# A change to a kernel

A Trainium2 kernel in raw Bass. Each change is traced through the code before it is run; then its result is given, and at the end why.

## The inputs

From the reference program:

~~~python
kernel_name = 'mk_decoder_preln_d1_seqx_r2_3ebc81'
~~~

The reference program's inputs, by name, type and shape:

~~~text
x: float32 [4, 2048, 512]
ctx_1024: float32 [4, 77, 512]
L0_attn_log_dt: float32 [64]
L0_attn_log_Lambda_real: float32 [64]
L0_attn_Lambda_imag: float32 [64]
L0_attn_V: complex64 [64, 64]
L0_attn_Vinv: complex64 [64, 64]
L0_xattn_Wq: float32 [512, 512]
L0_xattn_Wk: float32 [512, 512]
L0_xattn_Wv: float32 [512, 512]
L0_xattn_Wo: float32 [512, 512]
L0_ffn_W_exp: float32 [512, 2048]
L0_ffn_b_exp: float32 [2048]
L0_ffn_up_weights: float32 [11, 1024, 2, 2]
L0_ffn_up_bias: float32 [2048]
L0_ffn_down_weights: float32 [11, 1024, 2, 2]
L0_ffn_W_con: float32 [2048, 512]
L0_ffn_b_con: float32 [512]
L0_ffn_down_bias: float32 [512]
~~~

## The kernel

This version passes the check below. Parts that the changes do not touch are left out, as marked.

~~~python
import concourse.bass as bass
from concourse import mybir
from contextlib import ExitStack
import math
def decoder_layer(nc, x, ctxT, log_dt, log_re, lam_im, vt, vinv, wqT, wkT, wvT, woT, wexpT, bexp, upbias,
                  lo_up, lo_dn, hi_up, hi_dn, wcon, bcon, dbias, ident_in, out):
    F32, F32R, I32 = mybir.dt.float32, mybir.dt.float32r, mybir.dt.int32
    ALU = mybir.AluOpType
    ACT = mybir.ActivationFunctionType
    AX = mybir.AxisListType
    P = 128
    NB, S, D = x.shape
# ... lines 13 to 16 left out
    HD = D // NH
    KC = D // P
    HPC = P // HD
    CK = HPC * L
# ... lines 21 to 25 left out
    VW = [2 * HD, HPC * HD, HPC * HD]
    V_AT = [0, VW[0], VW[0] + VW[1], sum(VW)]
# ... lines 28 to 36 left out
    T = GT // P
    NG = NB * S // GT
# ... lines 39 to 82 left out
    ident = keep.put("ident", [P, P], F32)
# ... lines 84 to 198 left out
    X = r3.put("X", [P, 2 * T, D], F32)
# ... lines 200 to 210 left out
    xth, xtl = [t for _, t in sorted(xth, key=lambda v: v[0])], [t for _, t in sorted(xtl, key=lambda v: v[0])]
    U = nc.alloc_sbuf_tensor_at("U", [P, 4, GT], F32, offset=after_keep + 4 * T * D)
    before = spots[-1] + 8 * GT
# ... lines 214 to 229 left out
    G = [[nc.alloc_sbuf_tensor_at(f"G{q}_{c}", [P, GT], F32, offset=places[4 * c + q]) for c in range(HC)] for q in range(4)]
# ... lines 231 to 234 left out
    with ExitStack() as ctx:
        def sem(name):
            return ctx.enter_context(nc.semaphore(name))
        ps = ctx.enter_context(nc.psum_tensor("ps", [P, 8, 512], F32))
# ... lines 239 to 256 left out
        x_loaded, x1_stored = [sem(f"x_loaded{i}") for i in range(XS)], sem("x1_stored")
        ln_step, ln_var, ln_pow, ln_ready = sem("ln_step"), sem("ln_var"), sem("ln_pow"), sem("ln_ready")
        half_ready, xn1_ready = sem("half_ready"), sem("xn1_ready")
        t1_done, hi1_done, lo1_done = sem("t1_done"), sem("hi1_done"), sem("lo1_done")
        s5_done, x1_ready = sem("s5_done"), sem("x1_ready")
        x1_loaded, x2_stored = sem("x1_loaded"), sem("x2_stored")
        wq_loaded, wq_hi, wq_lo = sem("wq_loaded"), sem("wq_hi"), sem("wq_lo")
        wo_loaded, wo_hi, wo_lo = sem("wo_loaded"), sem("wo_hi"), sem("wo_lo")
        k_zero, v_zero, k_loaded, v_loaded = sem("k_zero"), sem("v_zero"), sem("k_loaded"), sem("v_loaded")
        p_zero = sem("p_zero")
        xn2_ready = sem("xn2_ready")
        pre_pe, pre_hi, pre_lo = sem("pre_pe"), sem("pre_hi"), sem("pre_lo")
        pe_slot, act_hi, dve_slot = sem("pe_slot"), sem("act_hi"), sem("dve_slot")
        s_done, top_ready, max_step, e_ready = sem("s_done"), sem("top_ready"), sem("max_step"), sem("e_ready")
        exp_ps, exp_done = sem("exp_ps"), sem("exp_done")
        sum_step, rinv_ready, p_ready = sem("sum_step"), sem("rinv_ready"), sem("p_ready")
        wc_loaded, wc_step, wc_ready = sem("wc_loaded"), sem("wc_step"), sem("wc_ready")
        wc_hi, wc_lo, wc_stored = sem("wc_hi"), sem("wc_lo"), sem("wc_stored")
        ob_loaded, ob_ready, out_stored = sem("ob_loaded"), sem("ob_ready"), sem("out_stored")
        x2_loaded = [sem(f"x2_loaded{i}") for i in range(2)]
        w_loaded = [sem(f"w_loaded{i}") for i in range(RING)]
        xn3_ready, x3_pe, x3_raw, x3_mix = sem("xn3_ready"), sem("x3_pe"), sem("x3_raw"), sem("x3_mix")
        x3_hi, x3_lo = sem("x3_hi"), sem("x3_lo")
        unit_done, first_copied, up_sum, gelu_done = sem("unit_done"), sem("first_copied"), sem("up_sum"), sem("gelu_done")
        mix_done, t1_mixed, t4_half, t4_mixed = sem("mix_done"), sem("t1_mixed"), sem("t4_half"), sem("t4_mixed")
        g_hi, g_lo = sem("g_hi"), sem("g_lo")
        xr_loaded, xr_ready, dn_sum, x_added, x_last = sem("xr_loaded"), sem("xr_ready"), sem("dn_sum"), sem("x_added"), sem("x_last")
        x_pre, last_half = sem("x_pre"), sem("last_half")
        LN_STEPS = 4
        HB = 2
        P_SLOT = {2: 0, 3: 4, 0: 14, 1: 21}
        O_SLOT = {2: 3, 3: 7, 0: 18, 1: 20}
        X_SLOT = (9, 11, 17, 19)
        V_SLOT = (8, 10, 12, 13)
        Q_SLOT = 24
        FIRST_X, FIRST_Q = (8, 9, 10, 11), (17, 24, 25, 27)
        x_slot = lambda g, c: X_SLOT[c] if g else FIRST_X[c]
        q_slot = lambda g, o: Q_SLOT + o if g else FIRST_Q[o]
        FIRST_SLOTS = FIRST_X + FIRST_Q + tuple(P_SLOT[t] + q for t in range(2) for q in range(3))
        SLOT_GROUP = [-1] * 3 + [-2] + [-1] * 3 + [-2] + [-1, 1, -1, 1, -1, -1] + [0] * 3 + [1, -1, 1, -1] + [0] * 3 + [1] * 4
        SLOTS, HI_SLOTS = 28, 24
        hi_slot = lambda n: n - sum(o < n for o in O_SLOT.values())
        A11, S2, A12, S3, S1, A22, S4 = range(PROD)
        B11, T2, B21, T3, T1, T4, B22 = range(PROD)
        Q11, Q12, Q21, Q22 = range(4)
        SPLIT_ORDER = (B11, T3, T2, B21, B22, T4, T1)
        FIRST_ORDER = (B11, B21, T3, T2, T1, T4, B22)
        MIX_BEFORE = {B11: 0, B21: 0, B22: 0, T3: 1, T2: 2, T4: 3, T1: 4}
        X_SOURCE = {B11: 0, T2: 0, T1: 0, T3: 1, T4: 1, B21: 2, B22: 3}
        UP_BANK = {A11: 0, S2: 1, S3: 2, A12: 0, S1: 3, A22: 2, S4: 3}
        DN_BANK = {A11: 0, S2: 2, S3: 4, A12: 0, S1: 2, A22: 4, S4: 2}
        UP_SUMS = SUM_U2, SUM_U3, SUM_22, SUM_21, SUM_12 = range(5)
        GELU_11, GELU_22, GELU_21, GELU_12 = range(4)
        DN_SUMS = DN_U2, DN_U3, DN_11, DN_22, DN_21, DN_12 = range(6)
        TURN_AT = 12
        FIRST_TURN = 0, 1, 4, 5, 2, 3, 6, 7
        X_MIX_AT = 24, 28, 32, 37
        X_HI_AT = 25, 27, 30, 33, 35, 38, 40
        X_LO_AT = 26, 30, 34, 39, 42, 46, 48
        DN_AT = 29, 35, 40, 44, 51, 55
        unit = lambda p, n: 2 * UNITS * p + n + 1
        up_unit = lambda p, c, j: unit(p, PROD * c + j)
        dn_unit = lambda p, e: unit(p, UNITS + e)
        summed = lambda p, c, i: 5 * HC * p + 5 * c + i + 1
        gelued = lambda p, c, i: 4 * HC * p + 4 * c + i + 1
        dn_summed = lambda p, i: 6 * p + i + 1
        copied = lambda p, c: (HC + 1) * p + c + 1
        mixed = lambda p, c, o: 2 * HC * p + 2 * c + (1 if o == T3 else 2)
        split = lambda p, e: UNITS * p + e + 1
        x_split = lambda p, o: PROD * p + (SPLIT_ORDER if p else FIRST_ORDER).index(o) + 1
        def after(eng, s, n):
            if not (isinstance(n, int) and n == 0):
                eng.wait_ge(s, n)
        class Link:
            def __init__(self, eng, s, n=0):
                self.eng, self.s, self.n = eng, s, n
            def __call__(self, ins, meanwhile=None):
# ... lines 334 to 338 left out
        class Slots:
# ... lines 340 to 343 left out
            def done(self, ins, n):
                ins.then_inc(self.s, n - self.last)
                self.last = n
# ... lines 347 to 351 left out
        for h in range(HPC):
# ... lines 353 to 358 left out
        assert [(h, c) for h, _, _, c, _ in pieces] == [(0, 0), (1, 0), (1, 1), (2, 1), (3, 1), (3, 2), (3, 2)]
        def split3(pe, bank, parts, first=True, last=True, go_on=False):
            n = 3 * len(parts)
            i = 0
            for ah, al, bh, bl in parts:
                for a, b in ((ah, bh), (ah, bl), (al, bh)):
                    mm = pe.matmul(bank, a, b, start=first and i == 0, stop=last and i == n - 1, skip_group_check=go_on)
# ... lines 366 to 370 left out
        assert sum(PER_GROUP) == PIECES and len(PER_GROUP) == NG
# ... lines 372 to 374 left out
        group_end = lambda g: sum(PER_GROUP[:g + 1])
# ... lines 376 to 382 left out
        def _(sp):
# ... lines 384 to 387 left out
            sp.dma_start(ident[:, :], ident_in).then_inc(ident_loaded, 16)
# ... lines 389 to 502 left out
            def store_x2(g):
                sp.wait_ge(dve_slot, SLOTS * g + O_SLOT[3] + 1)
# ... lines 505 to 600 left out
        def _(pool):
# ... lines 602 to 604 left out
            def low_paths(w, up, loaded, ready, stages=range(1, LOS)):
                pool.wait_ge(loaded, 16)
                for s in stages:
# ... lines 608 to 615 left out
                    ins = nc.gpsimd.tensor_tensor(new, new, old, ALU.mult)
# ... lines 617 to 713 left out
            def norm(g, has):
                if not has(0):
                    return
                if has(1):
# ... lines 718 to 722 left out
                for t in range(T):
# ... lines 724 to 726 left out
                    for f in range(KC):
                        mul = nc.gpsimd.tensor_tensor(e[:, f], e[:, f], r[:, f].unsqueeze(2).broadcast_to([P, HPC, L]), ALU.mult)
# ... lines 729 to 768 left out
        def _(act):
            A = nc.scalar.activation
            col = lambda k: sm[:, k:k + 1]
            act.wait_ge(s5_dve, 1)
            A(col(13), col(12), ACT.Sin)
            A(col(14), col(12), ACT.Sin, scale=0.5).then_inc(s5_act, 1)
            def apply_tile(xs, xn, t):
                return A(xn[:, t, :], xs[:, t, :], ACT.Identity, bias=nmr[:, t:t + 1], scale=rstd[:, t:t + 1])
# ... lines 777 to 780 left out
            def apply1(g, tiles=range(T)):
                act.wait_ge(ln_ready, g + 1)
                after(act, t1_done, KC * g)
                for t in tiles:
                    pairs = xn1[:, t // 2 * 2 * D:(t // 2 + 1) * 2 * D].rearrange("p (b t n) -> p t b n", t=2, n=HS)
                    A(pairs[:, t % 2], xa[:, xslot(g), t, :].rearrange("p (b n) -> p b n", n=HS), ACT.Identity,
                      bias=nmr[:, t:t + 1], scale=rstd[:, t:t + 1]).then_inc(xn1_ready, 1)
            def hi1_piece(g, c):
                act.wait_ge(t1_done, KC * g + c + 1)
                A(xt1h[:, g % 2, c, :], ps[:, c, :], ACT.Copy).then_inc(hi1_done, 1)
# ... lines 791 to 793 left out
            for f in range(KC):
                act.wait_ge(kv_pe, f + 1)
                A(kth[:, f, :], ps[:, 4 + f, 0:NB * L], ACT.Copy).then_inc(kv_hi, 1)
            act.wait_ge(r_zero, 1)
            for k in range(NB):
# ... lines 799 to 801 left out
                for h in range(min(2, NB - k)):
                    half = slice(h * HS, (h + 1) * HS)
                    hi = A(rh[half, (k + h) * HS:(k + h + 1) * HS], ps[half, k, 0:HS], ACT.Copy, scale=2.0)
# ... lines 805 to 807 left out
                if k < VT:
                    act.wait_ge(kv_pe, KC + k + 1)
                    A(vsh[0:v_rows[k], k, :], ps[0:v_rows[k], 4 + k, :], ACT.Copy).then_inc(kv_hi, 1)
# ... lines 811 to 813 left out
            def piece_back(n):
                act.wait_ge(piece_pe, n + 1)
                bank = ps[:, 6 + n % 2, :]
                after(act, stage_out[n % STAGES], 16 * (n // STAGES))
                rows = 1 if BL <= n < UH or BH <= n < DL else P
                ins = A(stage[n % STAGES][0:rows, :], bank[0:rows], ACT.Copy)
# ... lines 820 to 823 left out
            def hi_pre(out, n):
                act.wait_ge(pre_pe, n + 1)
                A(out, ps[:, n % KC, :], ACT.Copy).then_inc(pre_hi, 1)
            act.wait_ge(tup_ready, 1)
            act.wait_ge(tdn_ready, 1)
            for g in range(NG):
                for c in range(KC):
# ... lines 831 to 835 left out
                    if g == NG - 2 and c == 1:
                        act.wait_ge(wq_loaded, 16)
                        act.wait_ge(x1_stored, 16 * (NG - 4))
                        A(wqh[:, :, :], wq_raw[:, :, :], ACT.Copy, scale=SCALE).then_inc(wq_hi, 1)
# ... lines 840 to 847 left out
                hi_pre(woh[:, c, :], KC + c)
                if c == 1:
                    apply2(1)
            def apply3(g, a=0, b=T):
                act.wait_ge(ln_ready, 2 * NG + g + 1)
                xs = X[:, g % 2 * T:(g % 2 + 1) * T]
                for t in range(a, b):
                    ins = apply_tile(xs, xs, t)
                if b == T:
                    ins.then_inc(xn3_ready, 1)
            def raw_x(p, i, bank, to=None):
                act.wait_ge(x3_pe, 8 * p + i + 1)
                if p:
                    act.wait_ge(t1_mixed, HC * (p - 1) + i + 1)
                to = i if to is None else to
                A(rawx[:, to // 2, to % 2, :], ps[:, bank, :], ACT.Copy).then_inc(x3_raw, 1)
            def hi_x3(p, o):
                act.wait_ge(x3_raw, 8 * p + (8 if p or o not in (B11, B21) else 4))
                after(act, x3_mix, 4 * p + MIX_BEFORE[o])
                A(xth[o][:, :, :], rawx[:, X_SOURCE[o]], ACT.Copy).then_inc(x3_hi, 1)
            def high_weights(n):
                act.wait_ge(wc_ready, n + 1)
                A(wc_h[:, :, :], wc_s[:, :, :], ACT.Copy).then_inc(wc_hi, 1)
            def load_table(func):
                act.wait_ge(half_ready, 1)
                A(unused[:, :], mhalf[:, 0:1], func)
            load_table(ACT.Exp)
            his = Slots(act_hi, HI_SLOTS)
            def attn_act(g, has):
                his.start()
                def hi(out, n):
                    act.wait_ge(pe_slot, SLOTS * g + n + 1)
                    bank = ps[:, 4 + n % 4, :]
                    if len(out.shape) == 3:
                        bank = bank[0:out.shape[0]].rearrange("p (j n) -> p j n", j=4)
                    his.done(A(out, bank, ACT.Copy), hi_slot(n))
                def hi_p(t, d, qs=range(3)):
                    if has(d):
                        for q in qs:
                            part = (pth[:, 0:KC], pth[:, KC:2 * KC], pt2[0:KT])[q]
                            hi(part[:, :, t * P:(t + 1) * P], P_SLOT[t] + q)
                def hi_x(c):
                    if has(1):
                        hi(xt2h[:, c, :], x_slot(g, c))
                def hi_v(f):
                    if has(-1):
                        hi(aoh[:, f, :], V_SLOT[f])
                def hi_q(o):
                    if has(1):
                        hi(qh[:, o, :], q_slot(g, o))
                def exp(t):
                    if has(0):
                        act.wait_ge(top_ready, T * g + t + 1)
                        for h in range(HB, HPC):
                            for f in range(KC):
                                at, j = h * KC + f, f * HPC + h
                                e = A(es[t % 2][:, f, h * L:(h + 1) * L], ps[:, h, f * LP:f * LP + L], ACT.Exp,
                                      bias=rmax[:, t % 2, at:at + 1], accum_out=rsum[:, t % 2, j:j + 1])
                        e.then_inc(exp_ps, 1)
                        if t == 0:
                            hi_p(3, -1, range(2, 3))
                        act.wait_ge(e_ready, T * g + t + 1)
                        e = es[t % 2][:, :, 0:HB * L]
                        A(e, e, ACT.Exp).then_inc(exp_done, 1)
                if g == 0:
                    exp(0)
                    for c in range(KC):
                        hi_x(c)
                    exp(1)
                    act.wait_ge(upb_ready, 1)
                    for i, out in enumerate(stage_out):
                        act.wait_ge(out, stage_turns(PIECES, i))
                    act.wait_ge(p_zero, 1)
                    hi_p(0, 0)
# ... lines 922 to 936 stand in the diff
                        raw_x(0, i, i, FIRST_TURN[i])
                hi_p(3, -1, range(2 if has(0) else 3))
                exp(0)
                if has(1):
                    apply2(g + 1)
                if g == NG:
                    act.wait_ge(x2_stored, 16 * (NG - 2))
                    act.wait_ge(wc_stored, 32 * NG)
# ... lines 945 to 950 stand in the diff
                hi_v(1)
                hi_x(1)
                if g == NG:
                    apply3(1, 2, T)
                hi_v(2)
                hi_v(3)
                if 2 <= g < NG - 1:
                    high_weights(g)
                if g == NG:
                    hi_x3(0, B21)
                    for i in range(4, 8):
                        raw_x(0, i, i - 4, FIRST_TURN[i])
                    load_table(ACT.Gelu)
# ... lines 964 to 970 stand in the diff
                hi_x(3)
                hi_p(1, 0)
# ... lines 973 to 978 stand in the diff
                    act.wait_ge(x2_stored, 16 * NG)
                dst = G[q][c][:, :]
                A(dst, dst if src is None else src, ACT.Gelu, bias=up_b[:, chunk:chunk + 1]).then_inc(gelu_done, 1)
            def hi_g(p, e):
                o, c = divmod(e, HC)
                if o in (B11, B21, B22):
                    act.wait_ge(gelu_done, gelued(p, c, {B11: GELU_11, B21: GELU_21, B22: GELU_22}[o]))
                    src = G[{B11: Q11, B21: Q21, B22: Q22}[o]][c][:, :]
                elif o in (T2, T3):
                    act.wait_ge(mix_done, mixed(p, c, o))
                    src = G[Q12][c][:, :] if o == T3 else rawx[:, c // 2, c % 2, :]
                else:
                    act.wait_ge(t1_mixed if o == T1 else t4_mixed, HC * p + c + 1)
                    src = G[Q11 if o == T1 else Q21][c][:, :]
                if e >= GR:
                    act.wait_ge(unit_done, dn_unit(p, e - GR))
                elif p:
                    act.wait_ge(unit_done, unit(p, -1))
                A(gh[e % GR][:, :], src, ACT.Copy).then_inc(g_hi, 1)
            for p in range(NP):
                more = p < NP - 1
                for c in range(HC):
                    act.wait_ge(unit_done, up_unit(p, c, A11))
                    if c >= 2:
                        act.wait_ge(up_sum, summed(p, c - 2, SUM_12))
                    elif c:
                        after(act, x_last, p)
                    else:
                        after(act, x_added, 2 * p)
                    A(U[:, 2 - 2 * (c % 2)], ps[:, 4 * (c % 2) + UP_BANK[A11], :], ACT.Copy).then_inc(first_copied, 1)
                    act.wait_ge(unit_done, up_unit(p, c, A12))
                    gelu(p, c, Q11, GELU_11, c, ps[:, 4 * (c % 2) + UP_BANK[A12], :])
# ... lines 1011 to 1021 left out
                for e in range(GR, UNITS):
# ... lines 1023 to 1025 left out
                    if e == HC - 1 + GR:
                        act.wait_ge(unit_done, dn_unit(p, HC - 1))
                        act.wait_ge(up_sum, summed(p, HC - 1, SUM_12))
                        A(U[:, 0:2], ps[:, DN_BANK[A11]:DN_BANK[A11] + 2, :], ACT.Copy).then_inc(first_copied, 1)
# ... lines 1030 to 1035 left out
        def _(dve):
# ... lines 1037 to 1039 left out
            def exp(k, w, to):
                x, n, r, p, two = (sm[:, j:j + w] for j in (k, 20, 22, 24, 26))
                link(V.tensor_scalar(x, x, EXP_MAX, -EXP_MAX, ALU.min, ALU.max))
                link(V.tensor_scalar(n, x, 1.0 / math.log(2.0), MAGIC, ALU.mult, ALU.add))
                link(V.tensor_scalar(n, n, MAGIC, None, ALU.subtract))
                V.tensor_scalar(two.bitcast(I32), n, 127.0, 2.0 ** 23, ALU.add, ALU.mult)
                link(V.scalar_tensor_tensor(r, n, -LN2_HI, x, ALU.mult, ALU.add))
                link(V.scalar_tensor_tensor(r, n, -LN2_LO, r, ALU.mult, ALU.add))
                link(V.tensor_scalar(p, r, EXP_SERIES[0], None, ALU.mult))
                for c in EXP_SERIES[1:]:
                    link(V.scalar_tensor_tensor(p, p, c, r, ALU.add, ALU.mult))
                link(V.scalar_tensor_tensor(sm[:, to:to + w], p, 1.0, two, ALU.add, ALU.mult))
            dve.wait_ge(s5_loaded, 80)
            exp(0, 2, 3)
# ... lines 1054 to 1061 left out
            exp(5, 1, 6)
# ... lines 1063 to 1103 left out
            def bit_masks():
                dve.wait_ge(ident_loaded, 16)
                V.tensor_reduce(same[:, :], ident[:, :].rearrange("p (c l) -> p l c", l=LG), AX.X, ALU.add)
                for b in range(HIS):
                    cols = ident[:, :].rearrange("p (a v r) -> p v a r", v=2, r=LG << b)
# ... lines 1109 to 1142 left out
            def spread2(g, tiles):
                if tiles[0] == 0:
                    dve.wait_ge(x1_loaded, 16 * g + 16)
                ins = spread(x1[:, g % 4], tiles)
                if tiles[-1] == T - 1:
                    ins.then_inc(ln_step, 1)
# ... lines 1149 to 1153 left out
            for g in range(NG):
# ... lines 1155 to 1173 left out
                if g == NG - 2:
                    dve.wait_ge(wq_hi, 1)
                    V.scalar_tensor_tensor(wql[:, :, :], wq_raw[:, :, :], SCALE, raw(wqh[:, :, :]), ALU.mult, ALU.subtract).then_inc(wq_lo, 1)
                    spread2(0, range(T))
                    moments2(0)
            spread2(1, range(T))
# ... lines 1180 to 1183 left out
                dve.wait_ge(x2_loaded[g % 2], 16 * (g // 2) + 16)
                spread(X[:, g % 2 * T:(g % 2 + 1) * T], range(T)).then_inc(ln_step, 1)
            def mix_weights(n):
                link = Link(dve, wc_step, 2 * n)
                two = lambda o, a, b, op: V.tensor_tensor(wc_s[:, o], wc_s[:, a], wc_s[:, b], op)
                dve.wait_ge(wc_loaded, 32 * (n + 1))
                link(two(S1, S3, A22, ALU.add))
                two(S3, A11, S3, ALU.subtract)
                link(two(S2, S1, A11, ALU.subtract))
                two(S4, A12, S2, ALU.subtract)
                V.tensor_scalar(wc_s[:, A22], wc_s[:, A22], -1.0, None, ALU.mult).then_inc(wc_ready, 1)
            def low_weights(n, part):
                dve.wait_ge(wc_hi, n + 1)
                ops = slice(0, 4) if part == 0 else slice(4, PROD)
                sub(wc_s[:, ops], wc_s[:, ops], wc_h[:, ops]).then_inc(wc_lo, 1)
            def mix_x(p, i):
                rx = lambda o, a, b, op: V.tensor_tensor(rawx[:, o], rawx[:, a], rawx[:, b], op).then_inc(x3_mix, 1)
                dve.wait_ge(x3_raw, 8 * p + 8)
                if i == 0:
                    rx(1, 3, 1, ALU.subtract)
                    return
                dve.wait_ge(x3_mix, 4 * p + i)
                dve.wait_ge(x3_lo, x_split(p, (B11, T3, T2)[i - 1]))
                if i == 1:
                    rx(0, 1, 0, ALU.add)
                elif i == 2:
                    rx(1, 0, 2, ALU.subtract)
                else:
                    rx(0, 3, 0, ALU.subtract)
            def lo_x3(p, o):
                dve.wait_ge(x3_hi, x_split(p, o))
                sub(xtl[o][:, :, :], rawx[:, X_SOURCE[o]], xth[o][:, :, :]).then_inc(x3_lo, 1)
            los = Slots(dve_slot, SLOTS)
            def attn_dve(g, has):
                los.start()
                def lo(out, hi, n):
                    dve.wait_ge(act_hi, HI_SLOTS * g + hi_slot(n) + 1)
                    bank = ps[:, 4 + n % 4, :]
                    if len(out.shape) == 3:
                        bank = bank[0:out.shape[0]].rearrange("p (j n) -> p j n", j=4)
                    los.done(sub(out, bank, hi), n)
                def lo_p(t, d):
                    if has(d):
                        for q, part, high in ((0, ptl[:, 0:KC], pth[:, 0:KC]), (1, ptl[:, KC:2 * KC], pth[:, KC:2 * KC]),
                                              (2, pt2[KB:KB + KT], pt2[0:KT])):
                            tok = slice(t * P, (t + 1) * P)
                            lo(part[:, :, tok], high[:, :, tok], P_SLOT[t] + q)
                def lo_x(c):
                    if has(1):
                        lo(xt2l[:, c, :], xt2h[:, c, :], x_slot(g, c))
                def lo_v(f):
                    if has(-1):
                        lo(aol[:, f, :], aoh[:, f, :], V_SLOT[f])
                def lo_q(o):
                    if has(1):
                        lo(ql[:, o, :], qh[:, o, :], q_slot(g, o))
                def residual(t, d):
                    if has(d):
                        dve.wait_ge(pe_slot, SLOTS * g + O_SLOT[t] + 1)
                        xs = x1[:, (g + d + 4) % 4, t, :]
                        los.done(V.tensor_tensor(xs, xs, ps[:, 4 + O_SLOT[t] % 4, :], ALU.add), O_SLOT[t])
                def shift(t):
                    if not has(0):
                        return
                    n = T * g + t
                    sc = ps[:, 0:HPC, 0:KC * LP].rearrange("p h (f k) -> p h f k", k=LP)[:, :, :, 0:L]
                    mx = rmax[:, t % 2, :].rearrange("p (h f) -> p h f", f=KC)
                    dve.wait_ge(s_done, n + 1)
                    V.tensor_reduce(mx[:, HB:], sc[:, HB:], AX.X, ALU.max, negate=True).then_inc(top_ready, 1)
                    V.tensor_reduce(mx[:, 0:HB], sc[:, 0:HB], AX.X, ALU.max).then_inc(max_step, 1)
                    dve.wait_ge(max_step, n + 1)
                    V.tensor_tensor(es[t % 2][:, :, 0:HB * L].rearrange("p f (h k) -> p h f k", k=L), sc[:, 0:HB],
                                    mx[:, 0:HB].unsqueeze(3).broadcast_to([P, HB, KC, L]), ALU.subtract).then_inc(e_ready, 1)
                def sums(t):
                    if not has(0):
                        return
                    n = T * g + t
                    dve.wait_ge(exp_done, n + 1)
                    V.tensor_reduce(rsum[:, t % 2, :].rearrange("p (f h) -> p f h", f=KC)[:, :, 0:HB],
                                    es[t % 2][:, :, 0:HB * L].rearrange("p f (h k) -> p f h k", k=L), AX.X, ALU.add).then_inc(sum_step, 1)
                    dve.wait_ge(sum_step, n + 1)
                    dve.wait_ge(exp_ps, n + 1)
# ... lines 1266 to 1290 stand in the diff
                    moments2(g + 1)
                residual(2, -2)
                if g == NG:
                    spread3(1)
                if g == NG + 1:
                    mix_x(0, 3)
# ... lines 1297 to 1305 stand in the diff
                    spread3(0)
                sums(0)
                if g == NG:
                    moments(2 * NG + 1)
                residual(3, -2)
                if g == NG:
                    lo_x3(0, B11)
                if g == NG + 1:
# ... lines 1314 to 1324 stand in the diff
                lo_v(1)
                lo_x(1)
                lo_v(2)
                lo_v(3)
                if g == NG:
# ... lines 1330 to 1336 stand in the diff
                    moments(2 * NG)
                lo_x(2)
                residual(0, -1)
                if g == NG - 1:
                    low_weights(g, 0)
                if g == NG:
                    mix_x(0, 1)
                    lo_x3(0, T3)
                    lo_x3(0, T2)
                sums(2)
                if g == NG - 1:
                    low_weights(g, 1)
                lo_x(3)
                residual(1, -1)
                if g == NG:
                    mix_x(0, 2)
                if g == NG - 1:
                    shift(3)
# ... lines 1355 to 1361 stand in the diff
                    low_weights(g, 0)
                sums(3)
                if 0 <= g < NG - 1:
# ... lines 1365 to 1371 stand in the diff
            add = lambda o, a, b: V.tensor_tensor(o, a, b, ALU.add)
            def lo_g(p, e):
                o, c = divmod(e, HC)
                src = {B11: G[Q11], B21: G[Q21], B22: G[Q22], T3: G[Q12], T1: G[Q11], T4: G[Q21]}
                src = rawx[:, c // 2, c % 2, :] if o == T2 else src[o][c][:, :]
                dve.wait_ge(g_hi, split(p, e))
                sub(gl[e % GR][:, :], src, gh[e % GR][:, :]).then_inc(g_lo, 1)
            def last_adds(p):
                xs = X[:, T:2 * T, 0:HW]
                dve.wait_ge(xr_ready, 2 * p + 2)
                add(xs, xs, U[:, 0:2].rearrange("p a (t n) -> p (a t) n", n=HW)).then_inc(x_pre, 1)
                dve.wait_ge(x_pre, 1)
                for h in range(2):
                    if h == 0:
                        dve.wait_ge(last_half, 1)
                    else:
                        dve.wait_ge(unit_done, unit(p, 2 * UNITS - 1))
                    xs = X[:, T + 2 * h:T + 2 * h + 2, 0:HW]
                    add(xs, xs, ps[:, DN_BANK[S4] + h, :].rearrange("p (t n) -> p t n", n=HW)).then_inc(x_last, 1)
            def dn_add(p, i):
                two = lambda b: ps[:, b:b + 2, :]
                if p == NP - 1 and i == DN_12:
                    dve.wait_ge(dn_sum, dn_summed(p, DN_21))
                    last_adds(p)
                    return
                dve.wait_ge(unit_done, dn_unit(p, HC * {DN_U2: S2, DN_U3: S3, DN_22: S1, DN_11: A12, DN_21: A22, DN_12: S4}[i] + HC - 1))
                u2, u3 = U[:, 0:2], U[:, 2:4]
                if i == DN_U2:
                    dve.wait_ge(first_copied, copied(p, HC))
                    ins = add(u2, two(DN_BANK[S2]), u2)
                elif i == DN_U3:
                    dve.wait_ge(dn_sum, dn_summed(p, DN_U2))
# ... lines 1404 to 1505 left out
        def _(pe):
            def two(bank, a, b, c, d):
                pe.matmul(bank, a, b, start=True, stop=False)
                return pe.matmul(bank, c, d, start=False, stop=True)
# ... lines 1510 to 1537 left out
            def t1(g):
                for h in range(2):
                    pe.wait_ge(xn1_ready, T * g + 2 * h + 2)
                    for b in range(2 * KC):
# ... lines 1542 to 1544 left out
                        mm = pe.transpose(ps[:, c, at:at + P], xn1[:, (h * 2 * KC + b) * P:(h * 2 * KC + b + 1) * P], ident[:, :])
# ... lines 1546 to 1560 left out
            def piece(n):
                after(pe, piece_act, max(n - 1, 0))
                bank = ps[:, 6 + n % 2, :]
                if n < BL:
# ... lines 1565 to 1569 left out
                    mm = pe.matmul(bank, tup[:, c * P:(c + 1) * P], xu[:, c, :], start=True, stop=True)
                elif n < UH:
                    if n == BL:
                        pe.wait_ge(bias_loaded, 32)
                    for i in range(4):
                        c = 4 * (n - BL) + i
                        mm = pe.matmul(bank[0:1, i * P:(i + 1) * P], be[:, c:c + 1], tup[:, c * P:(c + 1) * P], start=True, stop=True)
                elif n < DH:
# ... lines 1578 to 1582 left out
                    for i in range(KC):
                        cols = slice(i * P, (i + 1) * P)
                        mm = pe.matmul(bank[:, cols], xg[:, j, cols], mq[0][:, j, :], start=True, stop=True)
                elif n < BH:
# ... lines 1587 to 1591 left out
                    mm = pe.matmul(bank, mq[1][:, j, :], yg[:, j, :], start=True, stop=True)
                elif n < DL:
                    if n == BH:
                        pe.wait_ge(bg_loaded, 16)
                    for i in range(4):
                        j = 4 * (n - BH) + i
                        mm = pe.matmul(bank[0:1, i * P:(i + 1) * P], bg[:, j:j + 1], mq[0][:, j, :], start=True, stop=True)
                else:
# ... lines 1600 to 1604 left out
                    mm = pe.matmul(bank, tdn[:, c * P:(c + 1) * P], yd[:, c, :], start=True, stop=True)
                mm.then_inc(piece_pe, 1)
            def turn2(bank, c):
                for t in range(T):
                    mm = pe.transpose(bank[:, t * P:(t + 1) * P], xn2[:, t, c * P:(c + 1) * P], ident[:, :])
                return mm
            def query(bank, o):
                cols = slice(o * P, (o + 1) * P)
                return split3(pe, bank, [(wqh[:, k, cols], wql[:, k, cols], xt2h[:, k, :], xt2l[:, k, :]) for k in range(KC)])
# ... lines 1614 to 1635 left out
            def turn3(p, i, bank):
                pe.wait_ge(xn3_ready, 2 * p + (2 if p else 1 + i // 2 % 2))
                grp, f = i // 2 % 2, i // 4 * 2 + i % 2
                for t in range(T):
                    mm = pe.transpose(ps[:, bank, t * P:(t + 1) * P], X[:, grp * T + t, f * P:(f + 1) * P], ident[:, :])
                mm.then_inc(x3_pe, 1)
            slots = Slots(pe_slot, SLOTS)
            def attn_pe(g, has):
                slots.start()
                def bank(n):
# ... lines 1646 to 1652 left out
                def scores(t):
                    if not has(0):
# ... lines 1655 to 1666 left out
                    for f in range(KC):
                        cols = slice(f * LP, (f + 1) * LP)
                        for i, (q, k) in enumerate(((q_hi, kh), (q_hi, kl), (q_lo, kh))):
                            for h in range(HPC):
# ... lines 1671 to 1673 left out
                def turn_p(t, d):
                    if not has(d):
                        return
                    pe.wait_ge(p_ready, T * g + T * d + t + 1)
                    for q in range(3):
                        b = bank(P_SLOT[t] + q)
                        for j in range(4):
                            keys = es[t % 2][:, j, q * P:min(q * P + P, CKP)]
                            mm = pe.transpose(b[0:keys.shape[1], j * P:(j + 1) * P], keys, ident[:, :])
                        slots.done(mm, P_SLOT[t] + q)
                def turn_x(c):
                    if not has(1):
                        return
                    if c == 0:
                        pe.wait_ge(xn2_ready, g + 2)
                    slots.done(turn2(bank(x_slot(g, c)), c), x_slot(g, c))
                def values(f):
                    if not has(-1):
                        return
                    if f == 0:
                        pe.wait_ge(dve_slot, SLOTS * g + P_SLOT[3] + 3)
                        pe.wait_ge(v_loaded, (g + GB - 1) // GB * 16 * 2 * len(pieces))
                    b = bank(V_SLOT[f])
                    passes = [(c, v, pt[:, KC * c + f, :]) for c in (1, 0) for v, pt in ((vh, pth), (vh, ptl), (vl, pth))]
                    passes[3:3] = [(2, v, pt2[:, f, :]) for v in (vh, vl)]
                    passes.append(passes.pop(1))
                    for i, (c, v, pt) in enumerate(passes):
                        mm = pe.matmul(b[0:VW[c]], v[:, f, V_AT[c]:V_AT[c + 1]], pt,
                                       start=(i == 0), stop=(i == len(passes) - 1))
                    slots.done(mm, V_SLOT[f])
                def project(t, d):
                    if not has(d):
                        return
                    if t == 0:
                        pe.wait_ge(dve_slot, SLOTS * g + V_SLOT[-1] + 1)
                        pe.wait_ge(wo_lo, 1)
                    tok = slice(t * P, (t + 1) * P)
                    slots.done(split3(pe, bank(O_SLOT[t]), [(aoh[:, f, tok], aol[:, f, tok], woh[:, f, :], wol[:, f, :])
                                                            for f in range(KC)]), O_SLOT[t])
                def turn_q(os):
                    if has(1):
# ... lines 1715 to 1725 stand in the diff
                    turn_p(1, 0)
                    scores(3)
                    turn_q(range(1, KC))
                    return
                turn_p(2, -1)
                project(2, -2)
                if g == NG:
                    pe.wait_ge(e_ready, T * NG)
                    pe.wait_ge(exp_ps, T * NG)
                    for i in range(4):
                        turn3(0, FIRST_TURN[i], i)
# ... lines 1737 to 1742 stand in the diff
                values(1)
                turn_x(1)
                values(2)
                values(3)
                if g == NG:
                    for i in range(4):
                        pe.wait_ge(x3_raw, i + 1)
                        turn3(0, FIRST_TURN[4 + i], i)
                turn_p(0, 0)
                scores(2)
                turn_x(2)
                project(0, -1)
                turn_x(3)
                project(1, -1)
                turn_p(1, 0)
                scores(3)
                turn_q(range(KC))
            attn_loop(pe, attn_pe)
            def weights(p, n):
                b = n // WB
                if n % WB == 0:
                    pe.wait_ge(w_loaded[b % RING], 16 * ((UNITS * p + b) // RING + 1))
                w = ring[:, b % RING, n % WB]
                return w[:, 0], w[:, 1]
            def up(p, c, j):
                wh, wl = weights(p, PROD * c + j)
                if c == 0:
                    pe.wait_ge(x3_lo, x_split(p, j))
                if j == A12:
                    pe.wait_ge(first_copied, copied(p, c))
                elif j == A22:
                    pe.wait_ge(up_sum, summed(p, c, SUM_U3))
# ... lines 1775 to 1781 left out
                elif p == 0:
                    if c == 0:
                        pe.wait_ge(x3_raw, 8)
                    else:
                        pe.wait_ge(dve_slot, SLOTS * (NG + 1) + O_SLOT[3] + 1)
# ... lines 1787 to 1792 left out
                bank = ps[:, 4 * (c % 2) + UP_BANK[j], :]
                split3(pe, bank, [(wh[:, k * P:(k + 1) * P], wl[:, k * P:(k + 1) * P], xth[j][:, k, :], xtl[j][:, k, :]) for k in range(2)],
# ... lines 1795 to 1852 left out
    return np.concatenate(out, axis=1)
# ... lines 1854 to 1898 left out
~~~

## The check

Each version is built for the chip and then run in the instruction-level simulator with its race detector on. The run must end, and the outputs must be finite and agree with the reference within bounds. A version can fail by a data race, a semaphore race, a deadlock, NaN or inf, wrong values, a read of memory that it has not written, or a refusal by the build. The simulator fills memory that was never written with NaN and refuses most reads of bytes that still belong to an earlier tile.

## Change 1, to the kernel above

~~~diff
--- before.py
+++ after.py
@@ -922,15 +922,15 @@
                     exp(2)
                     hi_q(0)
                     hi_p(1, 0)
+                    exp(3)
                     hi_q(1)
-                    exp(3)
                     hi_q(2)
                     hi_q(3)
-                    high_weights(0)
+                    return
+                hi_p(2, -1)
+                if g == 1:
                     act.wait_ge(wo_loaded, 16)
                     A(woh[:, :, :], wo_raw[:, :, :], ACT.Copy).then_inc(wo_hi, 1)
-                    return
-                hi_p(2, -1)
                 if g == NG:
                     apply3(0)
                     for i in range(4):
@@ -945,6 +945,8 @@
                     hi_x3(0, B11)
                 hi_v(0)
                 hi_x(0)
+                if g == 1:
+                    high_weights(0)
                 if g == NG:
                     apply3(1, 0, 2)
                 exp(1)
@@ -964,7 +966,7 @@
                     for o in FIRST_ORDER[2:]:
                         hi_x3(0, o)
                 hi_p(0, 0)
-                if g in (1, NG - 1):
+                if g == NG - 1:
                     high_weights(g)
                 hi_x(2)
                 exp(2)
@@ -973,6 +975,8 @@
                 exp(3)
                 for o in range(KC):
                     hi_q(o)
+                    if g == 1 and o == 0:
+                        high_weights(1)
             attn_loop(act, attn_act)
             def gelu(p, c, q, i, chunk, src=None):
                 if p == 0 and c == HC - 2 and i == 0:
@@ -1266,25 +1270,27 @@
                     V.reciprocal(rinv[:, t % 2, :], rsum[:, t % 2, :]).then_inc(rinv_ready, 1)
                 if g == 0:
                     shift(0)
+                    spread2(2, range(0, 2))
                     sums(0)
                     shift(1)
                     for c in range(KC):
                         lo_x(c)
                     sums(1)
+                    spread2(2, range(2, T))
                     shift(2)
                     for i, out in enumerate(stage_out):
                         dve.wait_ge(out, stage_turns(PIECES, i))
                     dve.wait_ge(p_zero, 1)
                     lo_p(0, 0)
-                    mix_weights(0)
                     sums(2)
+                    shift(3)
                     lo_q(0)
                     lo_p(1, 0)
-                    shift(3)
+                    sums(3)
                     lo_q(1)
                     lo_q(2)
+                    mix_weights(0)
                     lo_q(3)
-                    sums(3)
                     return
                 lo_p(2, -1)
                 if has(1) and g > 1:
@@ -1297,9 +1303,6 @@
                     lo_x3(0, T1)
                 shift(0)
                 if g == 1:
-                    low_weights(0, 0)
-                    low_weights(0, 1)
-                    spread2(2, range(T))
                     moments2(2)
                 lo_p(3, -1)
                 if g == NG - 1:
@@ -1314,11 +1317,11 @@
                     lo_x3(0, T4)
                     lo_x3(0, B22)
                 shift(1)
+                lo_v(0)
+                lo_x(0)
                 if g == 1:
                     dve.wait_ge(wo_hi, 1)
                     sub(wol[:, :, :], wo_raw[:, :, :], woh[:, :, :]).then_inc(wo_lo, 1)
-                lo_v(0)
-                lo_x(0)
                 if 2 <= g < NG:
                     mix_weights(g)
                 sums(1)
@@ -1330,7 +1333,8 @@
                     lo_x3(0, B21)
                     mix_x(0, 0)
                 if g == 1:
-                    mix_weights(g)
+                    low_weights(0, 0)
+                    low_weights(0, 1)
                 lo_p(0, 0)
                 shift(2)
                 if g == NG - 1:
@@ -1355,7 +1359,9 @@
                 lo_p(1, 0)
                 if not (g == NG - 1):
                     shift(3)
-                if has(2):
+                if g == 1:
+                    mix_weights(g)
+                if has(2) and g > 1:
                     spread2(g + 2, range(0, 3))
                 lo_q(0)
                 if 0 <= g < NG - 1:
@@ -1365,7 +1371,7 @@
                     low_weights(g, 1)
                 lo_q(1)
                 if has(2):
-                    spread2(g + 2, range(3, T))
+                    spread2(g + 2, range(3 if g > 1 else 0, T))
                 lo_q(2)
                 lo_q(3)
             attn_loop(dve, attn_dve)
@@ -1715,11 +1721,16 @@
                         pe.wait_ge(dve_slot, SLOTS * g + x_slot(g, 3) + 1)
                         for o in os:
                             slots.done(query(bank(q_slot(g, o)), o), q_slot(g, o))
+                def keep_clock(n):
+                    for _ in range(n):
+                        pe.matmul(ps[:, HPC - 1, 3 * P:4 * P], ident[:, :], ident[:, :], start=True, stop=True)
                 if g == 0:
                     scores(0)
                     for c in range(KC):
                         turn_x(c)
+                    keep_clock(4)
                     scores(1)
+                    keep_clock(13)
                     turn_p(0, 0)
                     scores(2)
                     turn_q(range(1))
@@ -1737,6 +1748,8 @@
                 scores(0)
                 turn_p(3, -1)
                 project(3, -2)
+                if g == 1:
+                    keep_clock(7)
                 scores(1)
                 values(0)
                 turn_x(0)
~~~

### Trace

1. The diff, in order.
 - ACT g=0: `exp(3)` moves ahead of `hi_q(1)`; `high_weights(0)` and the `woh` copy leave for g=1.
 - ACT g=1: the `woh` copy follows `hi_p(2, -1)`, `high_weights(0)` follows `hi_x(0)`, and `high_weights(1)` follows `hi_q(0)`.
 - DVE g=0: `spread2(2, ...)` arrives in two parts; `shift(3)` moves ahead of `lo_q(0)` and `lo_p(1, 0)`; `sums(3)` moves ahead of `lo_q(1)`; `mix_weights(0)` goes behind `lo_q(2)`.
 - DVE g=1: `spread2(2)` leaves, the `wol` subtraction follows `lo_x(0)`, `low_weights(0, ...)` moves behind `sums(1)`, `mix_weights(1)` follows `shift(3)`, and `spread2(3)` is done whole after `lo_q(1)`.
 - PE: `keep_clock` is new, with 4 and 13 matmuls in g=0 and 7 in g=1, all into `ps[:, HPC - 1, 3 * P:4 * P]`. The PE order of scores and turns stays.

2. ACT at g=0. The printed order is now `hi_q(0)`, `hi_p(1, 0)`, `exp(3)`, `hi_q(1)`, `hi_q(2)`, `hi_q(3)`. `exp(3)` waits for `top_ready` at 4, which the DVE's `shift(3)` raises. `hi_q(0)` waits for `pe_slot` at 18 (slot 17). `hi_p(1, 0)` waits at 22, 23 and 24 (slots 21 to 23). The ACT order is consistent with a PE that issues slot 17, slots 21 to 23, then `scores(3)`.

3. ACT at g=1, weights. `high_weights(0)` waits for `wc_ready` at 1, raised by `mix_weights(0)` near the end of DVE's g=0. `low_weights(0, 0)` waits for `wc_hi` at 1, raised after ACT's `hi_x(0)`. DVE has passed `lo_x(0)` by then, so those two engines show no cycle. `mix_weights(1)` precedes `lo_q(0)`, and ACT's `high_weights(1)` follows `hi_q(0)`, which needs only PE slot 24. The loads and stores of `wc_s` and `wc_h` are in left-out lines, so their order cannot be settled.

4. The `wo` split. `woh` is copied after `wait_ge(wo_loaded, 16)`; DVE waits for `wo_hi` at 1; PE waits for `wo_lo` at 1 in `project(0, -1)`, after `values(3)`. DVE subtracts after `lo_v(0)` and `lo_x(0)`, which need `values(0)` and `turn_x(0)`, both ahead of that project. The chain goes forward.

5. `spread2(2, range(0, 2))` waits for `x1_loaded` at 48; the load itself is left out. `ln_step` is raised once, by the part whose last tile is T - 1, so its total is unchanged. `moments2(2)` stays in g=1, behind it.

6. DVE at g=0, hand run of the end. Before: `sums(2)`, `lo_q(0)`, `lo_p(1, 0)`, `shift(3)`. After: `sums(2)`, `shift(3)`, `lo_q(0)`, `lo_p(1, 0)`, `sums(3)`. Can `shift(3)` run before `lo_q(0)`? It does `dve.wait_ge(s_done, n + 1)` with n = 3, so it needs `s_done` at 4, the fourth `scores`.

7. PE at g=0. After `scores(2)` come `turn_q(range(1))`, `turn_p(1, 0)`, `scores(3)`, `turn_q(range(1, KC))`. The slots are `FIRST_Q[0]` = 17 for q(0) and `P_SLOT[1]` = 21, 22, 23 for the probabilities. The bank used by the readers is `4 + n % 4`: slot 17 is bank 5, slot 21 is bank 5, slot 22 is bank 6, slot 23 is bank 7. So the first write of `turn_p(1, 0)` reuses the bank holding q(0).

8. What releases bank 5? The last reader of slot 17 is DVE's `lo_q(0)`: `los.done(sub(out, bank, hi), n)`, which raises `dve_slot` past 17. The body of `bank(n)` is left out. Could the passing kernel have ordered this another way? `turn_p` itself prints only `pe.wait_ge(p_ready, T * g + T * d + t + 1)`, here 2. That value belongs to tile 1, whose `rinv` comes from `sums(1)`, ahead of `lo_q(0)` on DVE in the old order as well, so it orders nothing about slot 17. The ACT read `hi_q(0)` also precedes the DVE read. A race-free old kernel therefore needs the wait on DVE's release inside `bank(21)`.

9. Closing the chain. DVE stands in `shift(3)` waiting for `s_done` at 4. PE reaches that only through `scores(3)`, after `turn_p(1, 0)`. PE stands at `bank(21)` until slot 17 is released. That release is `lo_q(0)`, which follows `shift(3)` on DVE. ACT cannot break it: `hi_q(0)` completes, then `hi_p(1, 0)` waits for slot 21. The Trainium skill's PSUM page gives the VectorE queue as strict FIFO, so `lo_q(0)` cannot overtake. The cycle is closed on every schedule. Were there no release wait, slot 21 would overwrite a bank that DVE has not read.

10. `sums(3)` before `lo_q(1)` needs `exp_done` at 4, from ACT's `exp(3)`, now ahead of `hi_q(1)`. By itself that pair agrees; the stall occurs before it.

11. `keep_clock`. Operands are `ident[:, :]` twice, fp32 in SBUF, 128 by 128 into 128 fp32 columns of one bank: legal shapes. `ident` has already been used by PE transposes. `start=True` clears bank 3's bits, but the call falls between whole `scores` groups, so no sum is broken.

12. Is bank 3 idle then? `keep_clock(4)` comes after `scores(0)` and four `turn_x`, before whatever `scores(1)` waits for. DVE's `shift(0)` reads `sc[:, HB:]`, banks 2 and 3, and ACT's `exp(0)` reads `ps[:, h]` for h = 2, 3. `turn_x` waits for `xn2_ready`, from `apply2(1)` done earlier, and its slots 8 to 11 are four separate banks, so none of these wait for those reads. The Trainium skill's PSUM page says a TensorE write and another engine's read in the same bank and quadrant collide even at disjoint columns. The definition of `LP` is left out, so whether columns 384 to 511 also overlap the score bytes is open. This is an unordered bank access on the printed lines; whether the detector counts by bank or by bytes is not settled by them, and the columns look chosen to miss the scores.

13. Weighing. The bank 3 access is a real hazard, met early, but its report depends on the granularity of the check. The cycle of steps 6 to 9 depends on no timing: `shift(3)` waits for `scores(3)`, `scores(3)` follows slot 21, slot 21 needs slot 17's bank back, and that bank is released only behind `shift(3)`. The forecast is a hang in g=0, with a race report on bank 3 as the second possibility.

Verdict before the run: it deadlocks (chance of passing: 4 in 100).

### Result

The version failed with a data race.

~~~text
PsumBankConflict: PSUM bank conflict (core 0): DVE READ(ps) and the earlier PE WRITE(ps) both use PSUM bank 3, partitions 0-31, and nothing orders them: the earlier instruction is PE instruction #1346 and engine DVE is only synchronized with PE instructions through #1328.
Prior Instruction I-15043 :  PE Matmult out=[dt.float32@ps_set+1920:[[4096, 128], [1, 128]]] in=[dt.float32@ident_49_set:[[128, 128], [1, 128]], dt.float32@ident_49_set:[[128, 128], [1, 128]]] start_tensor_calc=True stop_tensor_calc=True tile_size=(128, 128) tile_position=(0, 0) 
Current Instruction I-8225 : DVE TensorReduce wait:S[s_done]>=1 out=[dt.float32@rmax_61_set+8:[[32, 128], [1, 8]]] in=[dt.float32@ps_set+1024:[[4096, 128], [512, 2], [78, 4], [1, 77]]] op=AluOpType.max axis=AxisListType.X negate=True  update:S[top_ready]++1
~~~

## Trying a fix

Step 12: PE #1346 is `keep_clock` in bank 3, offset 1920 (column 384); DVE's `shift(0)` reads banks 2 and 3 from 1024, synchronized only through PE #1328. `exp_ps` covers both readers, since `exp` waits for `top_ready`. Steps 6 to 9's cycle also needs mending.

~~~diff
--- before.py
+++ after.py
@@ -1284,7 +1284,7 @@
                     lo_p(0, 0)
                     sums(2)
-                    shift(3)
                     lo_q(0)
                     lo_p(1, 0)
+                    shift(3)
                     sums(3)
                     lo_q(1)
@@ -1722,5 +1722,6 @@
                         for o in os:
                             slots.done(query(bank(q_slot(g, o)), o), q_slot(g, o))
-                def keep_clock(n):
+                def keep_clock(n, tiles):
+                    pe.wait_ge(exp_ps, tiles)
                     for _ in range(n):
                         pe.matmul(ps[:, HPC - 1, 3 * P:4 * P], ident[:, :], ident[:, :], start=True, stop=True)
@@ -1729,7 +1730,7 @@
                     for c in range(KC):
                         turn_x(c)
-                    keep_clock(4)
+                    keep_clock(4, 1)
                     scores(1)
-                    keep_clock(13)
+                    keep_clock(13, 2)
                     turn_p(0, 0)
                     scores(2)
@@ -1750,5 +1751,5 @@
                 project(3, -2)
                 if g == 1:
-                    keep_clock(7)
+                    keep_clock(7, T * g + 1)
                 scores(1)
                 values(0)
~~~

Each `keep_clock` call now follows the last read of bank 3 by the tile before it, and the next readers follow a later `scores`. The waits at 1, 2 and T * g + 1 need only scores and turns already issued, so they add no cycle. `shift(3)` behind `lo_p(1, 0)` lets PE reach `scores(3)`. The remaining risk is in the left-out loads: `x1_loaded` at 48 and the order of the `wc_s` transfers around the moved weight steps. Chance of passing: 70 in 100.

The patched version passed the check.

The run confirms the patched version, which was not run on a chip. The `exp_ps` waits cure the bank fault; `turn_p(0, 0)` now also waits for the PSUM reads of `exp(1)`, and the filler matmuls can no longer run during the bank 3 reads that they follow. The move of `shift(3)` was not tested alone and gives up its place ahead of `lo_q(0)` and `lo_p(1, 0)`. The waits need more than "only scores and turns": `exp(1)` follows `spread2(2, range(0, 2))`, hence `x1_loaded` at 48, and in g=1 `exp(0)` follows ACT's wait for `wo_loaded` at 16.

## Why change 1 failed

The rule is that two engines' accesses to one bank and partition range must be ordered, whatever the columns; the Trainium skill's PSUM page gives it as bank and quadrant. Before change 1 there was no `keep_clock`.

A run on a chip could go wrong too: that page reports `PSUM_COLLISION` and wrong read data even at disjoint columns, when the accesses overlap in time.

The trace in hindsight. Step 12 found the right pair, then left it open whether "the detector counts by bank or by bytes", and step 13 ranked it second. The bank and quadrant rule it had just cited decides the case, whatever `LP` is. The order was also printed: on PE `keep_clock(4)` stands before `scores(1)`, and the alleged stall lies at `turn_p(1, 0)`, after `scores(2)`.

Steps 6 to 9 describe a likely second fault, which no run reached. Step 9's "closed on every schedule" rests on a release wait inferred for `bank(n)`, whose body is left out. The patched version lacks this cycle, since `lo_q(0)` precedes `shift(3)`; its pass does not show that the cycle was there.

Step 12 also names ACT's `exp(0)` as a reader of bank 3; that conflict is likely but was not reported.

To carry over. When an access to PSUM is added, list every other engine's accesses to that whole bank and quadrant, and find the waits that order each against it; unused columns give no protection. Rank an unordered access by where it stands in the program, ahead of a stall that lies later.
